# A change to a kernel

A Trainium2 kernel in raw Bass. Each change is traced through the code before it is run; then its result is given, and at the end why.

## The inputs

The reference program's inputs, by name, type and shape:

~~~text
x: float32 [64, 128, 160]
ctx_2048: float32 [64, 77, 256]
fside_S_0: float32 [128]
L0_xattn_a1_wq: float32 [160, 1280]
L0_xattn_a1_wk: float32 [160, 1280]
L0_xattn_a1_wv: float32 [160, 1280]
L0_xattn_a1_wo: float32 [1280, 160]
L0_xattn_a1_bo: float32 [160]
L0_xattn_a2_wq: float32 [160, 1280]
L0_xattn_a2_wk: float32 [256, 1280]
L0_xattn_a2_wv: float32 [256, 1280]
L0_xattn_a2_wo: float32 [1280, 160]
L0_xattn_a2_bo: float32 [160]
L0_xattn_ff_w1: float32 [160, 1280]
L0_xattn_ff_b1: float32 [1280]
L0_xattn_ff_w2: float32 [640, 160]
L0_xattn_ff_b2: float32 [160]
L0_xattn_ln1_g: float32 [160]
L0_xattn_ln1_b: float32 [160]
L0_xattn_ln2_g: float32 [160]
L0_xattn_ln2_b: float32 [160]
L0_xattn_ln3_g: float32 [160]
L0_xattn_ln3_b: float32 [160]
L1_xattn_W_q: float32 [160, 160]
L1_xattn_W_k: float32 [256, 160]
L1_xattn_W_v: float32 [256, 160]
L1_xattn_W_k_ip: float32 [256, 160]
L1_xattn_W_v_ip: float32 [256, 160]
L1_xattn_W_out: float32 [160, 160]
L1_xattn_b_out: float32 [160]
~~~

## The kernel

This version passes the check below. Parts that the changes do not touch are left out, as marked.

~~~python
import concourse.bass as bass
from concourse import mybir
from contextlib import ExitStack
def xattn_program(nc: bass.Bass, D, out: bass.AP):
    fp32 = mybir.dt.float32
    f32r = mybir.dt.float32r
    ALU = mybir.AluOpType
    ACT = mybir.ActivationFunctionType
    AX = mybir.AxisListType.X
    x_dram, ctx_dram = D["x"], D["ctx_2048"]
    B, N, C = x_dram.shape
    T, E = ctx_dram.shape[1:]
    H, DH = 20, 64
    INNER = H * DH
    FF = 4 * C
    GB = 4
    GROUPS = B // GB
    NP = H // 2
    HB = GB // 2
    HT = HB * 128
    U0 = NP * 2
    M = C - 128
    NIP = 4
    TT = T - NIP
    TS = T + NIP + 1
    D1 = C // H
    GS = TT + NIP + 1
    GV = GS + 2 * D1
    W1 = 5
    SCALE0, SCALE1 = DH ** -0.5, D1 ** -0.5
    SEM_SCALE, EPS_LN, EPS_L2 = 0.5, 1e-5, 1e-12
    K0 = [N, T]
    NL0 = 2 * U0
    F = FF // 128
    STEP = 60
    L1_SLOT = [4, 5, 7, 8, 10, 11, 13, 14, 16, 17, 22, 24, 27, 30, 33, 37, 42, 47, 50, 53]
    LAST_L1_SLOT = list(range(4, 14)) + list(range(20, 30))
    L0_SLOT = [s for s in range(STEP) if s not in L1_SLOT]
    NORM_SLOT = {(0, 0): -12, (0, 1): 2, (1, 0): 27, (1, 1): 40, (2, 0): 52, (2, 1): 65, (3, 0): 60, (3, 1): 71}
    FF_SLOT = [55, 55, 56, 56, 57] + [68, 68, 69, 69, 70]
    Q1_SLOT = [62, 73]
    PREP_SLOT = [23, 31]
# ... lines 43 to 50 stand in the diff
            return ctx.enter_context(nc.sbuf_tensor(name, shape, dt))
        def split_weights(name, n):
            return (sb(name + "_hi", [128, n], f32r), sb(name + "_lo", [128, n], f32r),
# ... lines 54 to 59 left out
        w_o = [sb("w_o0", [128, NP, C]), sb("w_o1", [128, NP, C])]
# ... lines 61 to 74 left out
        ident = sb("ident", [128, 128])
# ... lines 76 to 78 left out
        own_head = small[0:H * NIP, :].rearrange("p (h d) -> p h d", d=D1)
        p_half = sb("p_half", [128, H])
        p_mhalf = sb("p_mhalf", [128, GB])
        xres = sb("xres", [128, 3, HB, C])
        x1 = sb("x1", [128, GB, C])
        shared = sb("shared", [128, HB, E])
        cin, gl = shared[0:TS, :, :], shared[:, :, :]
# ... lines 86 to 92 stand in the diff
        mv = sb("mv", [128, HB, 2])
# ... lines 94 to 108 stand in the diff
        vip_sb = spare[0:GB * NIP, 320:320 + C]
        ipTs = spare[0:H * NIP, 480:608]
        q1T = sb("q1T", [128, 2, 2, HT])
        vbd_sb = sb("vbd_sb", [H * NIP, 2, H, D1])
        gv = sb("gv", [TT, 2, NP, GV])
        sip = sb("sip", [128, 2, H, NIP])
        qq = sb("qq", [128, 2, H])
        rr = sb("rr", [128, 2, H])
        r20 = sb("r20", [128, 4, H])
        o1 = sb("o1", [128, 2, H, D1])
        sem4 = sb("sem4", [128, 2, H, NIP])
# ... lines 120 to 130 stand in the diff
        stage_used = sem("stage_used")
        plain_in = sem("plain_in")
        hi_done = sem("hi_done")
# ... lines 134 to 139 left out
            SPLITS.append(([(D[name][128:C, :], M * r, M * r + M) for r in range(4)], tiles[2][:, :], None, n))
        for name, tile in (("L0_xattn_a2_wk", w_kc), ("L0_xattn_a2_wv", w_vc),
                           ("L1_xattn_W_k", w_k1), ("L1_xattn_W_v", w_v1)):
# ... lines 143 to 149 stand in the diff
        PLAIN.append((w_2[:, :, :], D["L0_xattn_ff_w2"].rearrange("(p k) n -> k p n", k=128)))
        for w, t in (("L1_xattn_W_k_ip", w_kip), ("L1_xattn_W_v_ip", w_vip)):
# ... lines 152 to 161 left out
        with nc.Block() as block:
            @block.sync
            def _(sp):
                count = [0, 0]
                for i, (parts, _, _, n) in enumerate(SPLITS):
                    if i >= 2:
                        sp.wait_ge(stage_used, i - 1)
                    for src, p0, p1 in parts:
                        sp.dma_start(stage[i % 2][p0:p1, 0:n], src).then_inc(stage_in[i % 2], 16)
            @block.scalar
            def _(act):
# ... lines 173 to 175 left out
                for i, (parts, hi, lo, n) in enumerate(SPLITS):
                    count[i % 2] += 16 * len(parts)
                    act.wait_ge(stage_in[i % 2], count[i % 2])
                    nc.scalar.activation(hi, stage[i % 2][:, 0:n], mybir.ActivationFunctionType.Copy)\
# ... lines 180 to 182 left out
            def _(dve):
                for i, (parts, hi, lo, n) in enumerate(SPLITS):
                    s = stage[i % 2]
                    dve.wait_ge(hi_done, i + 1)
                    if lo is not None:
                        nc.vector.tensor_tensor(lo, s[:, 0:n], hi.bitcast(fp32), ALU.subtract).then_inc(stage_used, 1)
                    else:
                        nc.vector.tensor_tensor(hi[M:2 * M], s[M:2 * M, 0:n], hi[M:2 * M].bitcast(fp32), ALU.subtract)
# ... lines 191 to 197 stand in the diff
            def _(pool):
                g = nc.gpsimd
# ... lines 200 to 207 left out
                done(g.memset(ident[:, :], 0.0))
                done(g.affine_select(out=ident[:, :], in_=ident[:, :], compare_op=ALU.not_equal, fill=1.0,
                                     base=0, pattern=[[-1, 128]], channel_multiplier=1))
                done(g.memset(is_ip[:, :], 1.0))
                done(g.affine_select(out=is_ip[:, :], in_=is_ip[:, :], compare_op=ALU.is_ge, fill=0.0,
                                     base=-T, pattern=[[0, 1]], channel_multiplier=1))
                done(g.tensor_scalar(not_ip[:, :], is_ip[:, :], -1.0, 1.0, ALU.mult, ALU.add))
                done(g.memset(own16, 1.0))
                done(g.affine_select(out=own16, in_=own16, compare_op=ALU.is_ge, fill=0.0,
                                     base=0, pattern=[[-D1, 16]], channel_multiplier=1))
                done(g.affine_select(out=own16, in_=own16, compare_op=ALU.is_ge, fill=0.0,
                                     base=D1 - 1, pattern=[[D1, 16]], channel_multiplier=-1))
                done(g.tensor_tensor(head_of_row[:, :], own16[:, 0:4], own16[:, 4:8], ALU.add))
                done(g.tensor_tensor(head_of_row[:, :], head_of_row[:, :], own16[:, 8:12], ALU.add))
                done(g.tensor_tensor(head_of_row[:, :], head_of_row[:, :], own16[:, 12:16], ALU.add))
                done(g.memset(own_head, 1.0))
                done(g.affine_select(out=own_head, in_=own_head, compare_op=ALU.is_ge, fill=0.0,
                                     base=0, pattern=[[-NIP, H], [0, D1]], channel_multiplier=1))
                done(g.affine_select(out=own_head, in_=own_head, compare_op=ALU.is_ge, fill=0.0,
                                     base=NIP - 1, pattern=[[NIP, H], [0, D1]], channel_multiplier=-1))
                pk = pick[:, :, :].rearrange("p b (h n) -> p b h n", n=NIP)
                done(g.memset(pick[:, :, :], 0.0))
                done(g.affine_select(out=pk, in_=pk, compare_op=ALU.not_equal, fill=1.0, base=0,
                                     pattern=[[-NIP, GB], [0, H], [-1, NIP]], channel_multiplier=1))
        names = ["x_in0", "x_in1", "x_in2", "c_in", "out_done0", "out_done1", "job_full",
# ... lines 233 to 239 stand in the diff
                 "qq_done", "n20_done", "d_chain", "tail_part", "sip_done", "sipe_done", "mask_done",
                 "ipT_done", "o1_done", "o1T_done", "y_done", "pool_own"]
        S = {n: sem(n) for n in names}
        def l1_slots(g):
            return L1_SLOT if g < GROUPS - 1 else LAST_L1_SLOT
        UNIT_AT = {}
        for g in range(GROUPS):
            for n, s in enumerate(L0_SLOT):
                UNIT_AT[STEP * g + s] = ("l0", g, n)
            for k, s in enumerate(l1_slots(g)):
                UNIT_AT[STEP * (g + 1) + s] = ("l1", g, k)
# ... lines 251 to 257 stand in the diff
        def slots(at):
            table = {}
# ... lines 260 to 262 left out
        NORMS = sorted((STEP * g + s, g, k, h) for g in range(GROUPS) for (k, h), s in NORM_SLOT.items())
# ... lines 264 to 266 left out
        preps_at = slots((STEP * g + PREP_SLOT[h], (g, h)) for g in range(GROUPS) for h in range(2))
        tails_at = slots((tail_slot(g, b) + d, (g, b, d)) for g in range(GROUPS) for b in range(GB) for d in range(-1, 9))
        def ctx1_slot(g, b):
            return STEP * g + (CTX1_SLOT if g < GROUPS - 1 else LAST_CTX1_SLOT)[b]
        def k1_slot(g, h, r):
            return STEP * g + (K1_SLOT if g < GROUPS - 1 else LAST_K1_SLOT)[h][r]
        late_at = slots(
            [(t + 1, ("v", u[1], u[2] // 2)) for t, u in UNIT_AT.items() if u[0] == "l0" and u[2] % 2 == 0]
            + [(t + (1 if k == 3 else 2), ("xT", g, k, h)) for t, g, k, h in NORMS]
            + [(STEP * g + Q1_SLOT[h], ("q1", g, h)) for g in range(GROUPS) for h in range(2)]
            + [(STEP * g + PREP_SLOT[h] + 1, ("cT", g, h)) for g in range(GROUPS) for h in range(2)]
            + [(tail_slot(g, b) + d, (kind, g, b)) for d, kind in ((5, "ipT"), (6, "ip"), (7, "oT1"), (8, "y"))
               for g in range(GROUPS) for b in range(GB)]
            + [(STEP * g + s + 1, ("down", g, i)) for g in range(GROUPS) for i, s in enumerate(FF_SLOT)]
            + [(STEP * g + s, ("ff", g, i)) for g in range(GROUPS) for i, s in enumerate(FF_SLOT)]
# ... lines 282 to 296 stand in the diff
        def bank(name):
            return PG[JOB[name] % len(PG)]
        def x_of(g, h):
            return xres[:, (2 * g + h) % 3, :, :]
        def block_of(g, n):
# ... lines 302 to 307 stand in the diff
                if g0 >= 0:
                    engine.wait_ge(S["pv_done"], PLACE[("l1", g0, W1 * b0 + W1 - 1)] + 1)
            @block.sync
            def _(sp):
                def load_context(g, h):
                    for rows, t0, t1 in ((slice(0, T), 0, T), (slice(T, T + NIP), TT, T)):
                        sp.dma_start(cin[rows, :, :], ctx_dram[GB * g + HB * h:GB * g + HB * h + HB, t0:t1, :]
                                     .rearrange("b t e -> t b e")).then_inc(S["c_in"], 16)
                def store(g, b):
                    sp.wait_ge(S["y_done"], GB * g + b + 1)
                    sp.dma_start(out[GB * g + b], x1[:, b, :]).then_inc(S[f"out_done{b // HB}"], 16)
                def load_x(g, h):
                    g0, h0 = divmod(2 * g + h - 3, 2)
                    if g0 >= 0:
                        sp.wait_ge(S["down_added"], NTH[("down", g0, F * h0)])
                    sp.dma_start(x_of(g, h), x_dram[GB * g + HB * h:GB * g + HB * h + HB].rearrange("b n c -> n b c"))\
# ... lines 324 to 326 left out
                for g in range(GROUPS + 1):
                    if g >= 2:
                        store(g - 2, 3)
                    if g < GROUPS:
                        if g >= 1:
                            sp.wait_ge(S["h_done"], NTH[("ff", g - 1, 2 * F - 1)])
# ... lines 333 to 337 left out
                    if g < GROUPS:
                        sp.wait_ge(S["job_full"], JOB[("cT", g, 0)] + 1)
# ... lines 340 to 349 left out
            def _(pe):
                mm = nc.tensor.matmul
                tr = nc.tensor.transpose
# ... lines 353 to 376 left out
                def wait_nT(g, k, h):
                    pe.wait_ge(S["nT_act"], NORM[(g, k, h)] + 1)
                    pe.wait_ge(S["nT_dve"], NORM[(g, k, h)] + 1)
                def job(name):
                    kind, g, i = name[0], name[1], name[-1]
                    if JOB[name] >= len(PG):
                        pe.wait_ge(*read_out(JOBS[JOB[name] - len(PG)]))
                    ps = bank(name)
                    if kind == "cT":
                        pe.wait_ge(S["c_dve"], HB * (2 * g + i + 1))
                        for c in range(2):
                            for b in range(HB):
                                last = tr(ps[:, TS * (HB * c + b):TS * (HB * c + b + 1)],
                                          cin[:, b, 128 * c:128 * c + 128], ident[0:TS, 0:TS])
                    elif kind == "xT":
                        pe.wait_ge(S["nx_done"], NORM[name[1:]] + 1)
                        for part in range(2):
                            for b in range(HB):
                                last = tr(ps[:, HT * part + 128 * b:HT * part + 128 * b + 128],
                                          nx[:, b, 128 * part:128 * part + 128], ident[:, :])
                    elif kind == "qk":
                        a, h, p = i // U0, i // NP % 2, i % NP
                        if p == 0:
                            wait_nT(g, a, h)
                            if a == 1:
                                pe.wait_ge(S["cT_act"], 2 * g + h + 1)
                                pe.wait_ge(S["cT_dve"], 2 * g + h + 1)
                        rows160(ps[:, 0:HT], w_q[a], 128 * p, h)
                        if a == 0:
# ... lines 406 to 415 stand in the diff
                            o = ps[0:K0[a], 256 * b:256 * b + 256]
                            if a == 0:
                                last = rows160_out(o, w_v0, 128 * p, 256, h, b)
                            else:
                                last = ctx_rows(o, w_vc, 128 * p, 256, HB * h + b, T)
                    elif kind == "ff":
# ... lines 422 to 424 left out
                        rows160(ps[:, 0:HT], w_1, FF + 128 * t, 2)
                        last = rows160(ps[:, HT:2 * HT], w_1, 128 * t, 2)
                    elif kind == "down":
                        pe.wait_ge(S["h_done"], NTH[("ff", g, i)])
                        for b in range(HB):
                            last = mm(ps[:, C * b:C * b + C], hT[:, NTH[name] % 2, 128 * b:128 * b + 128], w_2[:, i % F, :],
                                      start=True, stop=True)
                    elif kind == "q1":
# ... lines 433 to 453 left out
                    elif kind == "ipT":
                        pe.wait_ge(S["mask_done"], GB * g + i + 1)
                        last = tr(ps[0:H * NIP, 0:128], sip[:, i % 2, :, :].rearrange("p h n -> p (h n)"), ident[:, :])
                    elif kind == "ip":
                        pe.wait_ge(S["ipT_done"], GB * g + i + 1)
                        last = mm(ps[:, 0:C], ipTs[:, :], vbd_sb[:, i % 2, :, :].rearrange("p h d -> p (h d)"),
                                  start=True, stop=True)
                    elif kind == "oT1":
                        pe.wait_ge(S["o1_done"], GB * g + i + 1)
# ... lines 463 to 465 left out
                    elif kind == "y":
                        pe.wait_ge(S["o1T_done"], GB * g + i + 1)
                        mm(ps[:, 0:C], o1T[:, 0:128], w_out[:, :], start=True, stop=False)
                        last = mm(ps[:, 0:C], o1T[96:128, 128:256], small[96:128, :], start=False, stop=True)
                    last.then_inc(S["job_full"], 1)
                def wo(g, n):
                    m, p = NL0 * g + n, n % NP
                    pe.wait_ge(S["ots_done"], m + 1)
                    if p == 0 and m > 0:
                        pe.wait_ge(S["x_done"], block_of(g, n))
                    for b in range(HB):
                        last = mm(PW[:, C * b:C * b + C], OTs[:, n % 2, 128 * b:128 * b + 128], w_o[n // U0][:, p, :],
                                  start=(p == 0 and b == 0), stop=(p == NP - 1), skip_group_check=True)
                    last.then_inc(S["wo_done"], 1)
                def scores(u):
                    place, (layer, g, n) = PLACE[u], u
                    if place >= 2:
                        pe.wait_ge(S["sub_done"], place - 1)
                    ps = PS[place % 2]
                    if layer == "l0":
                        J, kstep = (N, 128) if n < U0 else (T, TS)
                        pe.wait_ge(S["qk_done"], NL0 * g + n + 1)
                        for b in range(HB):
                            last = mm(ps[:, 2 * J * b:2 * J * b + 2 * J], qk[:, n % 2, 0, 128 * b:128 * b + 128],
                                      qk[:, n % 2, 1:3, kstep * b:kstep * b + J], start=True, stop=True)
                    else:
                        b, w = n // W1, n % W1
# ... lines 493 to 497 left out
                        last = mm(ps[:, 0:4 * T], q1T[row:row + 32, h, r, 128 * (b % HB):128 * (b % HB) + 128],
                                  kbd[row:row + 32, r, b % HB, :, :].rearrange("p h t -> p (h t)"),
                                  start=True, stop=True)
# ... lines 501 to 526 stand in the diff
                            pe.wait_ge(S["gv_done"], NTH[("ctx1", g, b)])
                            pe.wait_ge(S["gram_done"], NTH[("ctx1", g, b)])
                        for i in range(4):
                            off = D1 * (i % 2)
                            last = mm(PV[:, GV * i + off:GV * i + off + GS + D1],
                                      PTs[0:TT, place % 2, 128 * i:128 * i + 128],
                                      gv[:, b % 2, 2 * w + i // 2, off:off + GS + D1], start=True, stop=True)
                    last.then_inc(S["pv_done"], 1)
# ... lines 535 to 550 stand in the diff
            def _(act):
                a_ = nc.scalar.activation
                def take(name):
                    act.wait_ge(S["job_full"], JOB[name] + 1)
                    return bank(name)
                def job(name):
                    kind, g, i = name[0], name[1], name[-1]
                    if kind == "cT":
                        w = HB * TS
                        a_(cT[:, :, 0, w * i:w * i + w], take(name)[:, 0:2 * w].rearrange("p (c n) -> p c n", c=2),
                           ACT.Copy).then_inc(S["cT_act"], 1)
                    elif kind == "xT":
                        a_(nT[:, nT_of(name[2], i), 0:2, :].rearrange("p r n -> p (r n)"), take(name)[:, :], ACT.Copy)\
                            .then_inc(S["nT_act"], 1)
                    elif kind == "qk":
                        ps, kw = take(name), HT if i < U0 else HB * TS
                        a_(qk[:, i % 2, 0, :], ps[:, 0:HT], ACT.Copy)
                        for e in range(2):
# ... lines 569 to 579 stand in the diff
                        if NTH[name] > 2:
                            act.wait_ge(S["h_done"], NTH[name] - 2)
                        a_(gl[:, NTH[name] % 2, :], ps[:, 0:HT], ACT.Gelu, bias=b_1[:, F + t:F + t + 1])\
                            .then_inc(S["gelu_done"], 1)
                    elif kind == "q1":
                        a_(q1T[:, i, :, :].rearrange("p r n -> p (r n)"), take(name)[:, :], ACT.Copy)\
                            .then_inc(S["q1_done"], 1)
                    elif kind == "ctx1":
                        ps = take(name)
                        wait_gv_used(act, g, i)
                        a_(gv[:, i % 2, :, D1:D1 + TT], ps[0:TT, 0:TT].unsqueeze(1).to_broadcast([TT, NP, TT]), ACT.Copy)
                        a_(gv[:, i % 2, :, D1 + TT:D1 + T],
                           ps[0:TT, T:T + NIP].unsqueeze(1).to_broadcast([TT, NP, NIP]), ACT.Copy)\
                            .then_inc(S["gram_done"], 1)
                    elif kind == "ipT":
# ... lines 595 to 600 stand in the diff
                    if place >= 2:
                        act.wait_ge(S["pv_done"], place - 1)
                    J = K0[n // U0] if layer == "l0" else TT
                    a_(PTs[0:J, place % 2, :], PT[0:J, :], ACT.Copy).then_inc(S["pts_done"], 1)
                def exp(u):
# ... lines 606 to 612 stand in the diff
                    if g + h:
                        act.wait_ge(S["c_dve"], HB * (2 * g + h))
                    for b in range(HB):
                        if g + h + b:
# ... lines 617 to 625 stand in the diff
                    for g, b, part in tails_at(t):
                        if part == 3:
                            act.wait_ge(S["sip_done"], GB * g + b + 1)
                            e = sip[:, b % 2, :, :]
                            a_(e, e, ACT.Exp).then_inc(S["sipe_done"], 1)
                    for g, h in preps_at(t):
                        context_squares(g, h)
                    for name in late_at(t):
                        job(name)
            @block.vector
            def _(dve):
# ... lines 637 to 642 left out
                def take(name):
                    dve.wait_ge(S["job_full"], JOB[name] + 1)
                    return bank(name)
# ... lines 646 to 690 left out
                def job(name):
                    kind, g, i = name[0], name[1], name[-1]
                    if kind == "cT":
                        ps = take(name)
# ... lines 695 to 697 left out
                        v.tensor_tensor(cT[:, :, 1, w * i:w * i + w], ps, cT[:, :, 0, w * i:w * i + w].bitcast(fp32),
                                        ALU.subtract)
                        for c in range(2):
                            last = v.tensor_copy(cipT[:, c, HB * NIP * i:HB * NIP * (i + 1)].rearrange("p (b n) -> p b n", n=NIP),
                                                 ps[:, c, :].rearrange("p (b t) -> p b t", t=TS)[:, :, TT:T])
                        last.then_inc(S["cT_dve"], 1)
                    elif kind == "xT":
                        ps, n = take(name), nT_of(name[2], i)
                        dve.wait_ge(S["nT_act"], NORM[name[1:]] + 1)
                        v.tensor_tensor(nT[:, n, 2, :], ps[:, 0:HT], nT[:, n, 0, :].bitcast(fp32), ALU.subtract)
                        v.tensor_tensor(nT[64:128, n, 1, :], ps[64:128, HT:2 * HT], nT[64:128, n, 1, :].bitcast(fp32),
# ... lines 709 to 715 stand in the diff
                        ps = take(name)
                        dve.wait_ge(S["gelu_done"], NTH[name])
                        v.scalar_tensor_tensor(hT[:, NTH[name] % 2, :], ps[:, HT:2 * HT], b_1[:, t:t + 1],
                                               gl[:, NTH[name] % 2, :], ALU.add, ALU.mult).then_inc(S["h_done"], 1)
                    elif kind == "down":
                        h, t = i // F, i % F
                        ps = take(name)
# ... lines 723 to 729 left out
                        v.tensor_tensor(x1[:, HB * h:HB * h + HB, :], ps[:, 0:HB * C].rearrange("p (b c) -> p b c", c=C),
                                        x, ALU.add).then_inc(S["down_added"], 1)
                    elif kind == "k1":
                        ps, r, kw = take(name), name[2], HB * TS
# ... lines 734 to 744 left out
                    elif kind == "vip":
                        v.tensor_copy(vip_sb[:, :], take(name)[0:GB * NIP, 0:C]).then_inc(S["vip_done"], 1)
                    elif kind == "ctx1":
# ... lines 748 to 750 left out
                        for h in range(2):
                            v.tensor_copy(gv[:, i % 2, :, (D1 + GS) * h:(D1 + GS) * h + D1],
                                          ps[0:TT, TS:TS + C].rearrange("p (q h d) -> p q h d", h=2, d=D1)[:, :, h, :])
                        v.tensor_tensor(vbd_sb[:, i % 2, :, :],
                                        ps[0:H * NIP, TS + C:TS + 2 * C].rearrange("p (h d) -> p h d", d=D1),
                                        own_head, ALU.mult).then_inc(S["gv_done"], 1)
                    elif kind == "ip":
                        o = o1[:, i % 2, :, :].rearrange("p h d -> p (h d)")
                        v.tensor_tensor(o, take(name)[:, 0:C], o, ALU.add).then_inc(S["o1_done"], 1)
                    elif kind == "y":
                        if i % HB == 0:
                            dve.wait_ge(S["bias_added"], NORM[(g, 3, i // HB)] + 1)
                        v.tensor_tensor(x1[:, i, :], take(name)[:, 0:C], x1[:, i, :], ALU.add).then_inc(S["y_done"], 1)
                def block_out(g, n):
                    dve.wait_ge(S["wo_done"], NL0 * g + n + 1)
                    dve.wait_ge(S["bias_added"], NORM[(g, n // U0, n // NP % 2)] + 1)
                    x = x_of(g, n // NP % 2)
                    v.tensor_tensor(x, PW[:, 0:HB * C].rearrange("p (b c) -> p b c", c=C), x, ALU.add)\
                        .then_inc(S["x_done"], 1)
                def softmax_in(u):
# ... lines 771 to 808 stand in the diff
                        v.tensor_tensor(o1[:, b % 2, 4 * w + h:4 * w + 3 + h:2, :], pv,
# ... lines 810 to 818 stand in the diff
                    if part == 0:
                        dve.wait_ge(S["n20_done"], j + 1)
                        then(v.tensor_tensor(r20[:, 1, :], r20[:, 0, :], rr[:, k, :], ALU.mult))
                        then(v.tensor_scalar(r20[:, 2, :], r20[:, 1, :], EPS_L2, None, ALU.max))
                        v.reciprocal(r20[:, 3, :], r20[:, 2, :]).then_inc(S["tail_part"], 1)
                    elif part == 1:
                        dve.wait_ge(S["tail_part"], 4 * j + 1)
                        then(v.scalar_tensor_tensor(sem4[:, k, :, :], sem4[:, k, :, :], SEM_SCALE,
                                                    r20[:, 3, :].unsqueeze(2).to_broadcast([128, H, NIP]), ALU.mult, ALU.mult))
                        v.scalar_tensor_tensor(e, e, SCALE1, sem4[:, k, :, :], ALU.mult, ALU.add)\
                            .then_inc(S["tail_part"], 1)
                    else:
                        dve.wait_ge(S["tail_part"], 4 * j + 2)
                        v.tensor_reduce(r20[:, 1, :], e, AX, ALU.max).then_inc(S["tail_part"], 1)
                        dve.wait_ge(S["tail_part"], 4 * j + 3)
                        v.tensor_tensor(e, e, r20[:, 1, :].unsqueeze(2).to_broadcast([128, H, NIP]), ALU.subtract)\
                            .then_inc(S["sip_done"], 1)
                def image_probs(g, b, part):
                    e, j = sip[:, b % 2, :, :], GB * g + b
                    if part == 3:
                        dve.wait_ge(S["sipe_done"], j + 1)
                        then(v.tensor_reduce(r20[:, 2, :], e, AX, ALU.add))
                        v.reciprocal(r20[:, 3, :], r20[:, 2, :]).then_inc(S["tail_part"], 1)
                    else:
                        dve.wait_ge(S["tail_part"], 4 * j + 4)
                        then(v.tensor_scalar(r20[:, 2, :], r20[:, 3, :], fside[:, 0:1], None, ALU.mult))
# ... lines 845 to 856 stand in the diff
                        job(name)
                    for g, k, h in norms_at(t):
# ... lines 859 to 866 left out
                    for g, b, part in tails_at(t):
                        if 0 <= part < 3:
                            image_scores(g, b, part)
                        elif 3 <= part < 5:
                            image_probs(g, b, part)
            @block.gpsimd
            def _(pool):
                gp = nc.gpsimd
# ... lines 875 to 879 left out
                def rstd_of(g, k, h):
                    pool.wait_ge(S["ln_stats"], REAL_NORM[(g, k, h)] + 1)
                    then(gp.tensor_scalar(vp[:, :].unsqueeze(2), mv[:, :, 1:2], EPS_LN, None, ALU.add))
                    gp.tensor_tensor(rstd[:, :], vp[:, :], p_mhalf[:, 0:HB], ALU.pow).then_inc(S["rstd_done"], 1)
                def add_bias(g, k, h):
# ... lines 885 to 887 left out
                    else:
                        x = x1[:, HB * h:HB * h + HB, :]
# ... lines 890 to 896 stand in the diff
                            add_bias(g, k, h)
                    for g, k, h in norms_at(t):
                        if k == 3:
                            add_bias(g, k, h)
                    for g, h in preps_at(t):
                        pool.wait_ge(S["c_sq"], HB * (2 * g + h + 1))
                        gp.tensor_tensor(cst[:, 1, :], cst[:, 0, :], p_half[0:TS, 0:HB], ALU.pow).then_inc(S["c_pow"], 1)
                    for g, b, part in tails_at(t):
                        if part == -1:
                            pool.wait_ge(S["qq_done"], W1 * (GB * g + b + 1))
                            gp.tensor_tensor(r20[:, 0, :], qq[:, b % 2, :], p_half[:, :], ALU.pow).then_inc(S["n20_done"], 1)
# ... lines 908 to 929 left out
~~~

## The check

Each version is built for the chip and then run in the instruction-level simulator with its race detector on. The run must end, and the outputs must be finite and agree with the reference within bounds. A version can fail by a data race, a semaphore race, a deadlock, NaN or inf, wrong values, a read of memory that it has not written, or a refusal by the build. The simulator fills memory that was never written with NaN and refuses most reads of bytes that still belong to an earlier tile.

## Change 1, to the kernel above

~~~diff
--- before.py
+++ after.py
@@ -43,8 +43,8 @@
     VIP_SLOT = 53
     K1_SLOT = {0: (54, 57), 1: (77, 78)}
     LAST_K1_SLOT = {0: (54, 57), 1: (74, 75)}
-    CTX1_SLOT = {0: 58, 1: 65, 2: 81, 3: 88}
-    LAST_CTX1_SLOT = {0: 58, 1: 65, 2: 79, 3: 84}
+    CTX1_SLOT = {0: 58, 1: 65, 2: 82, 3: 89}
+    LAST_CTX1_SLOT = {0: 58, 1: 65, 2: 80, 3: 85}
     ctx = ExitStack()
     with ctx:
         def sb(name, shape, dt=fp32):
@@ -86,7 +86,6 @@
         cT = sb("cT", [128, 2, 2, GB * TS], f32r)
         cipT = sb("cipT", [128, 2, GB * NIP])
         cst = sb("cst", [TS, 4, HB])
-        lt = sb("lt", [128, HB, C])
         nx = sb("nx", [128, HB, 256])
         nT = sb("nT", [128, 3, 3, HT], f32r)
         st6 = sb("st6", [128, HB, 6])
@@ -94,15 +93,15 @@
         rstd = sb("rstd", [128, HB])
         vp = sb("vp", [128, HB])
         qk = sb("qk", [128, 2, 3, HT])
-        v_sb = sb("v_sb", [128, 2, HB, 4, DH + 1])
-        SE = sb("SE", [128, 3, 512])
+        v_sb = sb("v_sb", [128, 2, HB, 4, DH])
+        SE = sb("SE", [128, 4, 512])
         PTs = sb("PTs", [128, 2, 512])
-        work = sb("work", [128, 1024])
-        ON = work[:, 0:512].rearrange("p (i n) -> p i n", i=2)
-        OTs = work[:, 512:1024].rearrange("p (i n) -> p i n", i=2)
+        OTs = sb("OTs", [128, 2, HT])
         mx = sb("mx", [128, 2, 4])
+        sums = sb("sums", [128, 2, 4])
         rs = sb("rs", [128, 2, 4])
         hT = sb("hT", [128, 2, HT])
+        lt = hT[:, :, :].rearrange("p a b -> p (a b)")[:, 0:HB * C].rearrange("p (b c) -> p b c", c=C)
         kbd = sb("kbd", [128, 2, HB, 4, T])
         spare = kbd[:, 1, :, :, :].rearrange("p b h t -> p (b h t)")
         pick = spare[0:GB * NIP, 0:GB * H * NIP].rearrange("p (b m) -> p b m", b=GB)
@@ -120,11 +119,11 @@
         o1T = sb("o1T", [128, 256])
         own16 = r20[:, 0, 0:16]
         csq = nx[0:TS, 0, :]
-        PG = [ctx.enter_context(nc.psum_tensor(f"PG{i}", [128, 512], fp32)) for i in range(2)]
+        PG = [ctx.enter_context(nc.psum_tensor(f"PG{i}", [128, 512], fp32)) for i in range(3)]
         PW = ctx.enter_context(nc.psum_tensor("PW", [128, 512], fp32))
         PS = [ctx.enter_context(nc.psum_tensor(f"PS{i}", [128, 512], fp32)) for i in range(2)]
         PT = ctx.enter_context(nc.psum_tensor("PT", [128, 512], fp32))
-        PVS = [ctx.enter_context(nc.psum_tensor(f"PV{i}", [128, 512], fp32)) for i in range(2)]
+        PVS = [ctx.enter_context(nc.psum_tensor(f"PV{i}", [128, 512], fp32)) for i in range(1)]
         def sem(name):
             return ctx.enter_context(nc.semaphore(name))
         stage_in = [sem("stage_in0"), sem("stage_in1")]
@@ -143,7 +142,7 @@
             n = D[name].shape[1]
             for c in range(2):
                 SPLITS.append(([(D[name][128 * c:128 * c + 128, :], 0, 128)], tile[:, c, 0, :], tile[:, c, 1, :], n))
-        stage = [SE[:, :, :].rearrange("p a b -> p (a b)"), qk[:, :, :, :].rearrange("p a i b -> p (a i b)")]
+        stage = [SE[:, 0:3, :].rearrange("p a b -> p (a b)"), qk[:, :, :, :].rearrange("p a i b -> p (a i b)")]
         PLAIN = []
         for a, w in enumerate(("L0_xattn_a1_wo", "L0_xattn_a2_wo")):
             PLAIN.append((w_o[a][:, :, :], D[w].rearrange("(p k) n -> k p n", k=128)))
@@ -191,7 +190,6 @@
                         nc.vector.tensor_tensor(hi[3 * M:4 * M], s[3 * M:4 * M, 0:n], hi[3 * M:4 * M].bitcast(fp32),
                                                 ALU.subtract).then_inc(stage_used, 1)
                 dve.wait_ge(stage_used, len(SPLITS))
-                nc.vector.memset(v_sb[:, :, :, :, :], 1.0)
                 nc.vector.memset(gv[:, :, :, :], 1.0)
                 nc.vector.memset(qk[:, :, :, :], 0.0)
             @block.gpsimd
@@ -233,7 +231,7 @@
                  "ln_stats", "ln_t", "rstd_done", "nx_done", "nT_act", "nT_dve", "bias_added",
                  "c_sq", "c_pow", "c_dve", "cT_act", "cT_dve",
                  "qk_done", "v_done",
-                 "s_done", "mx_done", "sub_done", "exp_done", "pt_done", "pts_done", "pv_done", "rs_done",
+                 "s_done", "mx_done", "sub_done", "exp_done", "sum_done", "p_done", "pt_done", "pts_done", "pv_done", "rs_done", "rr_done",
                  "on_done", "ots_done", "wo_done", "x_done",
                  "gelu_done", "h_done", "down_added",
                  "q1_done", "kbd_done", "vip_done", "gram_done", "gv_done",
@@ -251,7 +249,7 @@
         PLACE = {UNIT_AT[t]: i for i, t in enumerate(sorted(UNIT_AT))}
         FIRST, LAST = -STEP // 4, STEP * GROUPS + STEP
         def tail_slot(g, b):
-            return STEP * (g + 1) + l1_slots(g)[W1 * b + W1 - 1] + 5
+            return STEP * (g + 1) + l1_slots(g)[W1 * b + W1 - 1] + 6
         def l0_at(t):
             u = UNIT_AT.get(t)
             return u if u is not None and u[0] == "l0" else None
@@ -282,15 +280,15 @@
             + [(k1_slot(g, h, r), ("k1", g, r, h)) for g in range(GROUPS) for h in range(2) for r in range(2)]
             + [(STEP * g + VIP_SLOT, ("vip", g, 0)) for g in range(GROUPS)]
             + [(ctx1_slot(g, b), ("ctx1", g, b)) for g in range(GROUPS) for b in range(GB)])
-        def mid_jobs(t):
-            return [(kind,) + l0_at(t + d)[1:] for kind, d in (("qk", 2), ("ot", -4)) if l0_at(t + d) is not None]
-        JOBS = [j for t in range(FIRST, LAST) for j in mid_jobs(t) + late_at(t)]
+        def qk_at(t):
+            return [("qk",) + l0_at(t + 2)[1:]] if l0_at(t + 2) is not None else []
+        JOBS = [j for t in range(FIRST, LAST) for j in qk_at(t) + late_at(t)]
         JOB = {name: n for n, name in enumerate(JOBS)}
         NTH, seen = {}, {}
         for name in JOBS:
             NTH[name] = seen[name[0]] = seen.get(name[0], 0) + 1
         def read_out(name):
-            freed_by = {"xT": "nT_dve", "qk": "qk_done", "ot": "ots_done", "v": "v_done", "cT": "cT_dve", "ff": "h_done",
+            freed_by = {"xT": "nT_dve", "qk": "qk_done", "v": "v_done", "cT": "cT_dve", "ff": "h_done",
                         "down": "down_added", "q1": "q1_done", "k1": "kbd_done", "vip": "vip_done",
                         "ctx1": "gv_done", "ipT": "ipT_done", "ip": "o1_done", "oT1": "o1T_done", "y": "y_done"}
             return S[freed_by[name[0]]], NTH[name]
@@ -302,6 +300,12 @@
             return 4 * g + n // NP
         def nT_of(k, h):
             return h if k < 2 else 2
+        UNITS = [UNIT_AT[t] for t in sorted(UNIT_AT)]
+        def l1_count(g, k):
+            return GB * W1 * g + k + 1
+        def pv_read(place):
+            layer, g, n = UNITS[place]
+            return (S["ots_done"], NL0 * g + n + 1) if layer == "l0" else (S["on_done"], l1_count(g, n))
         with nc.Block() as block:
             def wait_gv_used(engine, g, b):
                 g0, b0 = divmod(GB * g + b - 2, GB)
@@ -406,10 +410,6 @@
                             last = rows160(ps[:, HT:2 * HT], w_k0, 128 * p, h)
                         else:
                             last = ctx_cols(ps[:, HT:HT + HB * TS], w_kc, 128 * p, h)
-                    elif kind == "ot":
-                        pe.wait_ge(S["on_done"], PLACE[("l0", g, i)] + 1)
-                        for b in range(HB):
-                            last = tr(ps[:, 128 * b:128 * b + 128], ON[:, i % 2, 128 * b:128 * b + 128], ident[:, :])
                     elif kind == "v":
                         a, h, p = 2 * i // U0, 2 * i // NP % 2, 2 * i % NP
                         for b in range(HB):
@@ -501,26 +501,30 @@
                     last.then_inc(S["s_done"], 1)
                 def probs_transposed(u):
                     place, (layer, g, n) = PLACE[u], u
-                    pe.wait_ge(S["exp_done"], place + 1)
+                    if layer == "l0":
+                        pe.wait_ge(S["p_done"], NL0 * g + n + 1)
+                    else:
+                        pe.wait_ge(S["exp_done"], place + 1)
                     if place >= 1:
                         pe.wait_ge(S["pts_done"], place)
                     J = K0[n // U0] if layer == "l0" else TT
                     for i in range(4):
-                        last = tr(PT[0:J, 128 * i:128 * i + 128], SE[:, place % 3, J * i:J * i + J], ident[:, :])
+                        last = tr(PT[0:J, 128 * i:128 * i + 128], SE[:, place % 4, J * i:J * i + J], ident[:, :])
                     last.then_inc(S["pt_done"], 1)
                 def probs_v(u):
                     place, (layer, g, n) = PLACE[u], u
                     pe.wait_ge(S["pts_done"], place + 1)
-                    PV = PVS[place % 2]
-                    if place >= 2:
-                        pe.wait_ge(S["on_done"], place - 1)
+                    PV = PVS[place % len(PVS)]
+                    if place >= len(PVS):
+                        pe.wait_ge(*pv_read(place - len(PVS)))
                     if layer == "l0":
                         pe.wait_ge(S["v_done"], (NL0 * g + n) // 2 + 1)
                         J = K0[n // U0]
                         for i in range(4):
-                            last = mm(PV[:, (DH + 1) * i:(DH + 1) * (i + 1)],
-                                      PTs[0:J, place % 2, 128 * i:128 * i + 128],
-                                      v_sb[0:J, n // 2 % 2, i // 2, 2 * (n % 2) + i % 2, :], start=True, stop=True)
+                            b, e = divmod(i, 2)
+                            last = mm(PV[DH * e:DH * e + DH, 128 * b:128 * b + 128],
+                                      v_sb[0:J, n // 2 % 2, b, 2 * (n % 2) + e, :],
+                                      PTs[0:J, place % 2, 128 * i:128 * i + 128], start=True, stop=True)
                     else:
                         b, w = n // W1, n % W1
                         if w == 0:
@@ -535,16 +539,14 @@
                 for t in range(FIRST, LAST):
                     if t + 1 in UNIT_AT:
                         scores(UNIT_AT[t + 1])
-                    if t - 1 in UNIT_AT:
-                        probs_transposed(UNIT_AT[t - 1])
-                    if l0_at(t + 2) is not None:
-                        job(("qk",) + l0_at(t + 2)[1:])
-                    if l0_at(t - 5) is not None:
-                        wo(*l0_at(t - 5)[1:])
+                    if t - 2 in UNIT_AT:
+                        probs_transposed(UNIT_AT[t - 2])
+                    for name in qk_at(t):
+                        job(name)
                     if l0_at(t - 4) is not None:
-                        job(("ot",) + l0_at(t - 4)[1:])
-                    if t - 2 in UNIT_AT:
-                        probs_v(UNIT_AT[t - 2])
+                        wo(*l0_at(t - 4)[1:])
+                    if t - 3 in UNIT_AT:
+                        probs_v(UNIT_AT[t - 3])
                     for name in late_at(t):
                         job(name)
             @block.scalar
@@ -569,11 +571,6 @@
                             last = a_(qk[DH * e:DH * e + DH, i % 2, 1 + e, 0:kw], ps[DH * e:DH * e + DH, HT:HT + kw],
                                       ACT.Copy)
                         last.then_inc(S["qk_done"], 1)
-                    elif kind == "ot":
-                        ps, m = take(name), NL0 * g + i
-                        if m >= 2:
-                            act.wait_ge(S["wo_done"], m - 1)
-                        a_(OTs[:, i % 2, :], ps[:, 0:HT], ACT.Copy).then_inc(S["ots_done"], 1)
                     elif kind == "ff":
                         h, t = i // F, i % F
                         ps = take(name)
@@ -595,6 +592,13 @@
                         a_(ipTs[:, :], take(name)[0:H * NIP, 0:128], ACT.Copy).then_inc(S["ipT_done"], 1)
                     elif kind == "oT1":
                         a_(o1T[:, :], take(name)[:, 0:256], ACT.Copy).then_inc(S["o1T_done"], 1)
+                def ot_out(u):
+                    place, (layer, g, n) = PLACE[u], u
+                    m = NL0 * g + n
+                    act.wait_ge(S["pv_done"], place + 1)
+                    if m >= 2:
+                        act.wait_ge(S["wo_done"], m - 1)
+                    a_(OTs[:, n % 2, :], PVS[place % len(PVS)][:, 0:HT], ACT.Copy).then_inc(S["ots_done"], 1)
                 def pt_out(u):
                     place, (layer, g, n) = PLACE[u], u
                     act.wait_ge(S["pt_done"], place + 1)
@@ -606,7 +610,7 @@
                     place, (layer, g, n) = PLACE[u], u
                     act.wait_ge(S["sub_done"], place + 1)
                     J, scale = (K0[n // U0], SCALE0) if layer == "l0" else (TT, SCALE1)
-                    e = SE[:, place % 3, 0:4 * J]
+                    e = SE[:, place % 4, 0:4 * J]
                     a_(e, e, ACT.Exp, scale=scale).then_inc(S["exp_done"], 1)
                 def context_squares(g, h):
                     act.wait_ge(S["c_in"], 32 * (2 * g + h + 1))
@@ -617,9 +621,11 @@
                             act.wait_ge(S["c_sq"], HB * (2 * g + h) + b)
                         a_(csq, cin[:, b, :], ACT.Square, accum_out=cst[:, 0, b:b + 1]).then_inc(S["c_sq"], 1)
                 for t in range(FIRST, LAST):
-                    if t - 1 in UNIT_AT:
-                        pt_out(UNIT_AT[t - 1])
-                    for name in mid_jobs(t):
+                    if l0_at(t - 4) is not None:
+                        ot_out(UNIT_AT[t - 4])
+                    if t - 2 in UNIT_AT:
+                        pt_out(UNIT_AT[t - 2])
+                    for name in qk_at(t):
                         job(name)
                     if t in UNIT_AT:
                         exp(UNIT_AT[t])
@@ -709,7 +715,7 @@
                                         ALU.subtract).then_inc(S["nT_dve"], 1)
                     elif kind == "v":
                         ps, J = take(name), K0[2 * i // U0]
-                        v.tensor_copy(v_sb[0:J, i % 2, :, :, 0:DH],
+                        v.tensor_copy(v_sb[0:J, i % 2, :, :, :],
                                       ps[0:J, :].rearrange("p (b h d) -> p b h d", b=HB, h=4)).then_inc(S["v_done"], 1)
                     elif kind == "ff":
                         h, t = i // F, i % F
@@ -771,38 +777,39 @@
                     place, (layer, g, n) = PLACE[u], u
                     dve.wait_ge(S["s_done"], place + 1)
                     J, step = (K0[n // U0],) * 2 if layer == "l0" else (TT, T)
-                    e = SE[:, place % 3, 0:4 * J]
+                    e = SE[:, place % 4, 0:4 * J]
                     sc = PS[place % 2][:, 0:4 * step].rearrange("p (i j) -> p i j", j=step)
                     v.tensor_reduce(mx[:, place % 2, :], sc[:, :, 0:J], AX, ALU.max).then_inc(S["mx_done"], 1)
                     dve.wait_ge(S["mx_done"], place + 1)
-                    if place >= 3:
-                        dve.wait_ge(S["pt_done"], place - 2)
+                    if place >= 4:
+                        dve.wait_ge(S["pt_done"], place - 3)
                     last = v.tensor_tensor(e.rearrange("p (i j) -> p i j", j=J), sc[:, :, 0:J],
                                            mx[:, place % 2, :].unsqueeze(2).to_broadcast([128, 4, J]), ALU.subtract)
                     if layer == "l1":
                         b, w = n // W1, n % W1
+                        if w == 0 and GB * g + b >= 2:
+                            dve.wait_ge(S["job_full"], JOB[("ipT",) + divmod(GB * g + b - 2, GB)] + 1)
                         last = v.tensor_copy(sip[:, b % 2, 4 * w:4 * w + 4, :], sc[:, :, TT:T])
                     last.then_inc(S["sub_done"], 1)
+                def prob_sums(u):
+                    place, (layer, g, n) = PLACE[u], u
+                    m, J = NL0 * g + n, K0[n // U0]
+                    dve.wait_ge(S["exp_done"], place + 1)
+                    v.tensor_reduce(sums[:, n % 2, :], SE[:, place % 4, 0:4 * J].rearrange("p (i j) -> p i j", j=J), AX, ALU.add)\
+                        .then_inc(S["sum_done"], 1)
+                    dve.wait_ge(S["sum_done"], m + 1)
+                    if m >= 2:
+                        dve.wait_ge(S["p_done"], m - 1)
+                    v.reciprocal(rs[:, n % 2, :], sums[:, n % 2, :]).then_inc(S["rs_done"], 1)
                 def unit_out(u):
                     place, (layer, g, n) = PLACE[u], u
-                    PV = PVS[place % 2]
+                    PV, j = PVS[place % len(PVS)], l1_count(g, n)
                     dve.wait_ge(S["pv_done"], place + 1)
-                    if layer == "l0":
-                        m = NL0 * g + n
-                        o = PV[:, 0:4 * (DH + 1)].rearrange("p (i d) -> p i d", d=DH + 1)
-                        v.reciprocal(rs[:, n % 2, :].unsqueeze(2), o[:, :, DH:DH + 1]).then_inc(S["rs_done"], 1)
-                        dve.wait_ge(S["rs_done"], place + 1)
-                        if m >= 2:
-                            dve.wait_ge(S["job_full"], JOB[("ot",) + divmod(m - 2, NL0)] + 1)
-                        v.tensor_tensor(ON[:, n % 2, :].rearrange("p (i d) -> p i d", d=DH), o[:, :, 0:DH],
-                                        rs[:, n % 2, :].unsqueeze(2).to_broadcast([128, 4, DH]), ALU.mult)\
-                            .then_inc(S["on_done"], 1)
-                        return
                     b, w = n // W1, n % W1
                     o = PV[:, 0:4 * GV].rearrange("p (i d) -> p i d", d=GV)
                     r = rr[:, b % 2, 4 * w:4 * w + 4]
-                    v.reciprocal(r.unsqueeze(2), o[:, :, D1 + T:D1 + T + 1]).then_inc(S["rs_done"], 1)
-                    dve.wait_ge(S["rs_done"], place + 1)
+                    v.reciprocal(r.unsqueeze(2), o[:, :, D1 + T:D1 + T + 1]).then_inc(S["rr_done"], 1)
+                    dve.wait_ge(S["rr_done"], j)
                     for h in range(2):
                         pv = PV[:, 0:4 * GV].rearrange("p (q d) -> p q d", d=2 * GV)\
                             [:, :, (2 * GV - D1) * h:(2 * GV - D1) * h + D1]
@@ -810,9 +817,9 @@
                                         r[:, h:3 + h:2].unsqueeze(2).to_broadcast([128, 2, D1]), ALU.mult)
                     v.tensor_tensor(sem4[:, b % 2, 4 * w:4 * w + 4, :], o[:, :, D1 + TT:D1 + T],
                                     r.unsqueeze(2).to_broadcast([128, 4, NIP]), ALU.mult)
-                    gp = SE[:, place % 3, 0:4 * TT].rearrange("p (i j) -> p i j", j=TT)
+                    gp = SE[:, place % 4, 0:4 * TT].rearrange("p (i j) -> p i j", j=TT)
                     v.tensor_tensor(gp, o[:, :, D1:D1 + TT], gp, ALU.mult).then_inc(S["on_done"], 1)
-                    dve.wait_ge(S["on_done"], place + 1)
+                    dve.wait_ge(S["on_done"], j)
                     v.tensor_reduce(qq[:, b % 2, 4 * w:4 * w + 4], gp, AX, ALU.add).then_inc(S["qq_done"], 1)
                 def image_scores(g, b, part):
                     k, e, j = b % 2, sip[:, b % 2, :, :], GB * g + b
@@ -845,12 +852,14 @@
                         v.tensor_tensor(e, e, r20[:, 2, :].unsqueeze(2).to_broadcast([128, H, NIP]), ALU.mult)\
                             .then_inc(S["mask_done"], 1)
                 for t in range(FIRST, LAST):
-                    if t - 3 in UNIT_AT:
-                        unit_out(UNIT_AT[t - 3])
+                    if t - 4 in UNIT_AT and l0_at(t - 4) is None:
+                        unit_out(UNIT_AT[t - 4])
                     if t in UNIT_AT:
                         softmax_in(UNIT_AT[t])
-                    if l0_at(t - 5) is not None and l0_at(t - 5)[2] % NP == NP - 1:
-                        block_out(*l0_at(t - 5)[1:])
+                    if l0_at(t - 1) is not None:
+                        prob_sums(UNIT_AT[t - 1])
+                    if l0_at(t - 4) is not None and l0_at(t - 4)[2] % NP == NP - 1:
+                        block_out(*l0_at(t - 4)[1:])
                     for g, h in preps_at(t):
                         context_scale(g, h)
                     for name in late_at(t):
@@ -890,7 +899,16 @@
                         pool.wait_ge(S["nx_done"], NORM[(g, k, h)] + 1)
                     gp.tensor_tensor(x, x, bias[:, k, :].unsqueeze(1).to_broadcast([128, HB, C]), ALU.add)\
                         .then_inc(S["bias_added"], 1)
+                def normalise(u):
+                    place, (layer, g, n) = PLACE[u], u
+                    J = K0[n // U0]
+                    pool.wait_ge(S["rs_done"], NL0 * g + n + 1)
+                    e = SE[:, place % 4, 0:4 * J].rearrange("p (i j) -> p i j", j=J)
+                    gp.tensor_tensor(e, e, rs[:, n % 2, :].unsqueeze(2).to_broadcast([128, 4, J]), ALU.mult)\
+                        .then_inc(S["p_done"], 1)
                 for t in range(FIRST, LAST):
+                    if l0_at(t - 1) is not None:
+                        normalise(UNIT_AT[t - 1])
                     for g, k, h in norms_at(t - 1):
                         if k < 3:
                             rstd_of(g, k, h)
~~~

### Trace

1. The hunks in order.
 - `CTX1_SLOT` and `LAST_CTX1_SLOT`: entries 2 and 3 move one slot later.
 - `lt` loses its own buffer and becomes a view of `hT`.
 - `v_sb` drops its ones column; `SE` goes from 3 to 4 slots; `work`/`ON` go; `OTs` stands alone; `sums` is new.
 - `PG` has 3 banks, `PVS` has 1. `stage[0]` covers `SE[:, 0:3]`. The `v_sb` memset goes.
 - Semaphores `sum_done`, `p_done`, `rr_done` are new. `tail_slot` is +6. The "ot" jobs go. `pv_read` and `l1_count` are new.
 - PE: `probs_transposed` at t-2, `probs_v` at t-3, `wo` at t-4; the l0 PV product is written transposed.
 - ACT: `ot_out` copies PV to `OTs`. DVE: `prob_sums` is new, `unit_out` serves l1 only, the `sip` copy gets a wait, `block_out` moves to t-4. Pool: `normalise` is new.

2. Space and shapes. D1 = 8 fits C = 160 (M = 32), so `lt` needs 320 of the 512 words of `hT`. SBUF change in bytes: -1280 (`lt`) -64 (`v_sb`) +2048 (`SE`) -4096 (`work`) +2048 (`OTs`) +32 (`sums`), a decrease. PSUM: 3 + 1 + 2 + 1 + 1 = 8 banks, which is all of them.

3. New PV product. `PV[DH * e:DH * e + DH, 128 * b:128 * b + 128]` takes lhsT `v_sb[0:J, ..., :]` [J, 64] and rhs `PTs[0:J, ...]` [J, 128], giving [64, 128] at partition 0 or 64. Do the four `start=True` writes damage each other? The Trainium skill's PSUM page says the flag clears bits of bank × written quadrants and leaves data alone; each of the four is complete in one matmul, so nothing is lost. Columns 0:256 on all 128 partitions are written before `ot_out` reads `[:, 0:HT]`. The layout, head e and dim d on partitions with query at 128b, is what the transpose of `ON` gave, so `wo` sees the same operand.

4. Missing ones column. The sum now comes from `v.tensor_reduce(sums..., AX, ALU.add)` over the exponentials. Pool multiplies them by `rs`, so PV arrives normalised. `v_sb[0:J, i % 2, :, :, :]` is fully written by the "v" copy (2*4*64 = 512 words), so the deleted memset has no reader left. `SE` slot 3 is first written by `softmax_in` over 0:4J, and only that range is read.

5. The l0 chain for unit m at slot u. PE `scores` at u-1; DVE `softmax_in` at u; ACT `exp` at u; DVE `prob_sums` at u+1 waits `exp_done`, then `sum_done >= m + 1`; Pool at u+1 waits `rs_done >= m + 1`; PE transposes at u+2 after `p_done >= m + 1`. For m = 0 the values are 1, 1, 1. `rs_done` now counts only l0 units, because l1 uses `rr_done`. Can `rs` be overwritten early? For m = 2, `p_done >= 1` says Pool has finished m = 0. NL0 = 40 is even, so n%2 equals m%2. The Pool operands are all SBUF.

6. `SE` ring. Place p writes slot p%4 after `pt_done >= p - 3`, the transposes of p-4. An l1 unit also multiplies into its slot in `unit_out` and reduces it afterwards. Could `softmax_in(p)` come first? Place p-4 has a slot no later than t-4, and DVE runs `unit_out` for t-4 before `softmax_in(t)`. VectorE is strict FIFO by the skill's TensorE page, and between the gp reduce and the new subtract stand another reduce and a wait on `mx_done`. The gp write and its reduce are separated by `on_done >= j`.

7. One PV bank. `probs_v(p)` waits `pv_read(p - 1)`: `ots_done >= 40g+n+1` for l0, `on_done >= 20g+k+1` for l1. `on_done` is raised only by l1 units, in order, 20 per group, so the counts match. At a switch from l0 to l1 the ACT read is complete before PE writes, and only then can DVE read, so ACT and DVE never meet in the bank. The l1 increment sits on the last instruction that reads PV.

8. Does one bank close a cycle? PE at t: `probs_v` for t-3 needs the PV read of t-4, done by ACT or DVE at the head of their iteration t. Those wait for `pv_done` issued by PE at t-1. `wo` at t waits on the same `ot_out`; `ot_out` waits `wo_done >= m - 1`, issued for a unit at least two slots earlier. PE transposes of t-2 need Pool's work of t-1, which needs DVE's of t-1. `prob_sums` precedes `block_out`, `context_scale` and the late jobs in DVE, so Pool's first wait does not depend on anything Pool still owes there. No cycle.

9. `PTs` and `v_sb`. `pt_out(p)` waits `pv_done >= p - 1`, for PE at slot(p-2)+3, at most slot(p)+1, while ACT is at slot(p)+2. The "v" job of pair i runs at slot(2i)+1; the last reader of that half is unit 2i-3, with `probs_v` at most at slot(2i). The job follows it in PE order, matmuls complete in program order by the skill's TensorE page, and DVE waits `job_full`. `v_done` is met two slots before its use.

10. `block_out` at t-4 waits `wo_done`, produced by PE in iteration t. Block ends are slots 19, 34, 46, 59, so outputs come at 23, 38, 50, 63, ahead of the norms at 27, 40, 52, 65. The next block's `wo` waits `x_done` from an earlier DVE iteration.

11. `lt` over `hT`. Ff slots modulo 60 are 55-57 and 8-10, downs 56-58 and 9-11; norms are at 48, 2, 27, 40, 52, 5 for k < 3. Can `lt` be written while PE reads `hT`? DVE passes the downs at 58 and 71 by `take`, which waits for PE, before the following norm; the k = 3 entry at 71 also comes after the late jobs. Can ff write `hT` while `lt` is live? Norm 52 feeds xT at 54 through `nx_done`, and ff at 55 comes behind that; 65, 67, 68 likewise. The lines that write and read `lt` are left out; the printed order leaves gaps at each crossing.

12. Tail shift, l1 frame. Tails are at 16, 23, 39, 59 (last group 14, 19, 30, 35). ctx1 for b = 2, 3 is at 22, 29 (last 20, 25), and `ip` of b-2 is at 22, 29 (20, 25). Does ctx1 overwrite `vbd_sb` before `ip` reads it? They share a slot. The old numbers tied too (81 with 60+15+6), and the late list names "ip" before "ctx1", which puts `ip` first on PE if `slots`, whose body is left out, keeps insertion order. The new tie is b = 1: ctx1 at 65 with the previous group's b = 3 `ip`, now also at 65. The list places it the same way, and DVE's write waits for ctx1's `job_full`, behind `ip`.

13. `sip`. The new wait needs the `ipT` of two batches back: 21 against start 22, 28 against 37, previous group's 64 against 71; last group 19 against 20, 24 against 25. Each is issued by PE one slot or more before, so no deadlock, and the write is ordered. `o1`: oT1 at 23 (21), next write behind PE `probs_v` at 25 (23). `r20[:, 0, :]`: Pool's write waits `qq_done`, raised after DVE's part 0 of the previous batch. Part -1 at last slot+5 follows `unit_out` at +4.

14. Other reuse. `cT` half 1 is rewritten at 32, after ctx1 at 29. y of b = 3 lands at 67, before `x1` is rewritten at 69. SP's `store(g - 2, 3)` unblocks at 60g+7, earlier than the `h_done` wait it already meets at 60g+10. `PG` with `len(PG)` = 3 waits on the third job back, and the removed "ot" entry has no remaining wait.

15. Weighing. No certain fault was found. The riskiest accesses are the `lt` alias and the new ctx1/ip tie at 65; the first is closed by DVE's `take` on each down together with `nx_done`, the second by PE order plus `job_full`. The single PV bank is closed by `pe.wait_ge(*pv_read(place - len(PVS)))`. The forecast is a pass, with residual doubt in the omitted norm lines and `slots`.

Verdict before the run: it passes the check (chance of passing: 85 in 100).

### Result

The version passed the check. It also gave the right result on a Trainium2 chip.

## Why change 1 passed

A near version failed with a data race:

~~~text
RaceCondition: Single-core race (core 0)
WRITE(sip) without proper synchronization with prior op READ(sip) which is PE instruction #1624, but this WRITE is only synchronized with PE instructions through #1623.
Prior Instruction I-2816 :  PE Matmult wait:S[mask_done]>=1 out=[dt.float32@PG0_set:[[512, 80], [1, 128]]] in=[dt.float32@ident_set:[[128, 128], [1, 128]], dt.float32@sip_set:[[160, 128], [1, 80]]] start_tensor_calc=True stop_tensor_calc=True is_transpose=True tile_size=(128, 128) tile_position=(0, 0)  update:S[job_full]++1
[cut]
~~~

From that version to this one:

~~~diff
--- before.py
+++ after.py
@@ -788,4 +788,6 @@
                     if layer == "l1":
                         b, w = n // W1, n % W1
+                        if w == 0 and GB * g + b >= 2:
+                            dve.wait_ge(S["job_full"], JOB[("ipT",) + divmod(GB * g + b - 2, GB)] + 1)
                         last = v.tensor_copy(sip[:, b % 2, 4 * w:4 * w + 4, :], sc[:, :, TT:T])
                     last.then_inc(S["sub_done"], 1)
~~~

The reuse that decides it is `sip`. `softmax_in` overwrites `sip[:, b % 2, ...]` for batch b while PE's "ipT" transpose of batch b-2 reads the same half. With `tail_slot` at +6, "ipT" of batch 0 falls at 60+10+6+5 = 81, and batch 2 starts at 82. PE issues `scores` for slot 82 at the head of iteration 81, before that iteration's late jobs. So `s_done` for the new unit does not cover the transpose. At +5 the transpose fell at 80, ahead of those scores.

The near version lacked the `if w == 0` wait. Its message names READ(sip) by PE #1624, a transpose waiting `mask_done>=1` (the first batch), with the WRITE synchronised only through #1623. The write is likely the `sip` copy of batch 2; the message gives no batch for it. The added wait on `JOB[("ipT",) + divmod(GB * g + b - 2, GB)] + 1` makes DVE wait for that transpose. The last group is as tight: 19 against 20, and 24 against 25.

The wait closes no cycle: the transpose waits for `mask_done`, raised by DVE at slot 80, and for the read-out of the job three back in its `PG` bank, and neither needs DVE's work of slot 82. The deciding rule comes from the message and the code: the overwrite needs a wait that covers the last reader. The passing version ran clean in the simulator and was right on a chip; the near version on a chip is not run.

The trace in hindsight. The forecast was right. Step 13 decided it: "21 against start 22" is the tight pair, and it credits the new wait with ordering the write. It does not say that `s_done` is issued before the transpose, which is why the wait is needed, and step 15 ranked other accesses as riskiest. Step 11 rested on the left-out lines that use `lt`, and step 12 on the body of `slots`. The simulator pass settles both for the checker; the chip run adds one right result.

To carry over. When a change moves a reader one slot later in a software-pipelined schedule, recheck every overwrite that was ordered only by a semaphore of the reader engine's later work. Check whether that increment is still issued after the moved read, or whether an explicit wait covers it.
